# A change to a kernel

A Trainium2 kernel in raw Bass. Each change is traced through the code before it is run; then its result is given, and at the end why.

## The inputs

From the reference program:

~~~python
kernel_name = 'mk_adaln_d1_jaxref_r4_66d669'
~~~

The reference program's inputs, by name, type and shape:

~~~text
L0_attn_hidden_states: float32 [16, 512, 256]
L0_attn_Wq: float32 [256, 256]
L0_attn_bq: float32 [256]
L0_attn_Wk: float32 [256, 256]
L0_attn_bk: float32 [256]
L0_attn_Wv: float32 [256, 256]
L0_attn_bv: float32 [256]
L0_attn_dist_emb: float32 [511, 16]
L0_attn_Wo: float32 [256, 256]
L0_attn_bo: float32 [256]
L0_attn_ln_gamma: float32 [256]
L0_attn_ln_beta: float32 [256]
L0_ffn_w_router: float32 [8, 256]
L0_ffn_b_router: float32 [8]
L0_ffn_w_experts: float32 [8, 256, 256]
L0_ffn_b_experts: float32 [8, 256]
L0_c: float32 [16, 256]
L0_wmod: float32 [256, 1536]
~~~

## The kernel

This version passes the check below. Parts that the changes do not touch are left out, as marked.

~~~python
from contextlib import ExitStack
import concourse.bass as bass
from concourse import mybir
F32 = mybir.dt.float32
BF16 = mybir.dt.bfloat16
U32 = mybir.dt.uint32
ALU = mybir.AluOpType
ACT = mybir.ActivationFunctionType
P = 128
NB, S, E = 16, 512, 256
H = 16
D = E // H
M = 256
KC = E // P
TT = S // P
NE = 8
# ... lines 17 to 25 left out
GB = P // H
# ... lines 27 to 30 left out
NT = S // TB
# ... lines 32 to 34 left out
SA, CA1, GAG, GAB, SB, CB1, GB_ = range(7)
NMOD = 7
def later(engine, semaphore, value):
    if isinstance(value, int) and value <= 0:
        return
    engine.wait_ge(semaphore, value)
# ... lines 41 to 50 left out
def modulation(nc, ins, mod_d, tab_d):
    ctx = ExitStack()
    with ctx:
        def sb(name, shape, dt=F32):
            return ctx.enter_context(nc.sbuf_tensor(name, shape, dt))
        def sem(name):
            return ctx.enter_context(nc.semaphore(name))
# ... lines 58 to 87 left out
        with nc.Block() as block:
# ... lines 89 to 102 left out
            def _(act_e):
                act_e.wait_ge(loaded, 64)
                nc.scalar.activation(en[:], cT[:], ACT.Exp, scale=-1.0).then_inc(exp_done, 1)
# ... lines 106 to 114 left out
            def _(dve):
# ... lines 116 to 127 left out
                nc.vector.tensor_tensor(act[:], cT[:], rec[:], ALU.mult).then_inc(silu_done, 1)
# ... lines 129 to 135 left out
                nc.vector.tensor_tensor(parts[:, 2, :], res[:], parts[:, 1, :], ALU.subtract).then_inc(table_done, 1)
# ... lines 137 to 152 left out
                nc.vector.tensor_tensor(mod[:, GAB, :], gate[:, 0, :], beta[:], ALU.mult).then_inc(mod_done, 1)
# ... lines 154 to 160 left out
def projections(nc, ins, mod_d, h_d, qs_d, ks_d, qf_d, v_d, nb=NB):
    ctx = ExitStack()
    with ctx:
        def sb(name, shape, dt=F32):
            return ctx.enter_context(nc.sbuf_tensor(name, shape, dt))
        def ps(name, shape):
            return ctx.enter_context(nc.psum_tensor(name, shape, F32))
        def sem(name):
            return ctx.enter_context(nc.semaphore(name))
# ... lines 170 to 173 left out
        ident = sb("a_ident", [P, P])
        x = sb("a_x", [P, 2, TT, E])
        md = sb("a_mod", [P, 2, 2, E])
# ... lines 177 to 189 left out
        pT = ps("a_pT", [P, KC, S])
        pQ = ps("a_pQ", [P, 2, KC, S])
        pV = ps("a_pV", [P, TT, E])
        w_loaded = sem("a_w_loaded")
        ident_zero = sem("a_ident_zero")
        ident_done = sem("a_ident_done")
        x_loaded = [sem(f"a_x_loaded{u}") for u in range(2)]
        root_in = sem("a_root_in")
# ... lines 198 to 217 left out
        with nc.Block() as block:
            @block.sync
            def _(sp):
                for i, name in enumerate(("wq", "wk")):
                    sp.dma_start(wqk[:, i], ins[name].rearrange("(k p) n -> p k n", p=P)).then_inc(w_loaded, 16)
                    sp.dma_start(bqk[:, i], ins["b" + name[1]]).then_inc(w_loaded, 16)
                sp.dma_start(wv[:], ins["wv"].rearrange("(k p) n -> p k n", p=P)).then_inc(w_loaded, 16)
                sp.dma_start(bv[:], ins["bv"].partition_broadcast(P)).then_inc(w_loaded, 16)
                def store(pair, u):
                    b = 2 * pair + u
                    g, b8 = b // GB, b % GB
                    sp.wait_ge(h_done, b + 1)
                    sp.dma_start(h_v[b], h[:, u]).then_inc(h_stored[u], 16)
                    sp.wait_ge(vs_done, b + 1)
                    sp.dma_start(v_d[b], vs[:, u].rearrange("p h t d -> p (h t d)")).then_inc(v_stored[u], 16)
                    for i, dsts in enumerate((((qs_d, CW), (qf_d, S)), ((ks_d, CW),))):
                        sp.wait_ge(part0_done, 2 * b + i + 1)
                        sp.wait_ge(part1_done, 2 * b + i + 1)
                        sp.wait_ge(part2_done, 2 * b + i + 1)
                        for (dst, w), s, c in ((dw, s, c) for dw in dsts for s in range(3) for c in range(KC)):
                                to = dst[g, :, b8, s * D + c * (D // KC):s * D + (c + 1) * (D // KC), :, :]
                                sp.dma_start(to.rearrange("n d h w -> (d h) n w"),
                                             part[:, u, i, s, c, :].rearrange("p (n w) -> p n w", w=w)
                                             ).then_inc(q_stored[u], 16)
# ... lines 242 to 244 left out
                for u in range(2):
                    sp.wait_ge(h_stored[u], 16 * (nb // 2))
                    sp.wait_ge(v_stored[u], 16 * (nb // 2))
                    sp.wait_ge(q_stored[u], 16 * 18 * (nb // 2))
            @block.gpsimd
            def _(pool):
                def load(pair, u):
                    b = 2 * pair + u
                    later(pool, h_done, b - 1)
                    pool.dma_start(x[:, u], x_v[b]).then_inc(x_loaded[u], 16)
                    pool.dma_start(md[:, u], mod_d[b, SA:CA1 + 1, :].partition_broadcast(P)).then_inc(x_loaded[u], 16)
                load(0, 0)
                load(0, 1)
                nc.gpsimd.memset(ident[:], 0.0).then_inc(ident_zero, 1)
                pool.wait_ge(ident_zero, 1)
                nc.gpsimd.affine_select(out=ident[:], in_=ident[:], compare_op=ALU.not_equal, fill=1.0,
                                        base=0, pattern=[[-1, P]], channel_multiplier=1).then_inc(ident_done, 1)
                def modulate(pair, u):
# ... lines 263 to 266 left out
                    nc.gpsimd.tensor_tensor(h[:, u], xn[:, u], md[:, u, 1:2, :].to_broadcast([P, TT, E]),
                                            ALU.mult).then_inc(h_step, 1)
                    pool.wait_ge(h_step, b + 1)
                    nc.gpsimd.tensor_tensor(h[:, u], h[:, u], md[:, u, 0:1, :].to_broadcast([P, TT, E]),
                                            ALU.add).then_inc(h_done, 1)
# ... lines 272 to 281 left out
            def _(pe):
                pe.wait_ge(ident_done, 1)
                pe.wait_ge(w_loaded, 96)
# ... lines 285 to 311 left out
                def project(pair, u, more=True):
                    make_qk(pair, u)
                    if more:
                        turn(*((pair, 1) if u == 0 else (pair + 1, 0)))
                    make_v(pair, u)
# ... lines 317 to 325 left out
            def _(act):
                act.wait_ge(w_loaded, 96)
                def take_root(pair, u):
                    b = 2 * pair + u
                    act.wait_ge(root_in, b + 1)
                    nc.scalar.activation(root[:, u], var[:, u], ACT.Sqrt).then_inc(root_out, 1)
                def empty(pair, u):
                    b = 2 * pair + u
                    act.wait_ge(tr_done, b + 1)
                    later(act, v_done, b - 1)
                    nc.scalar.activation(hT[:, u], pT[:], ACT.Copy).then_inc(hT_done, 1)
                def split(pair, u, more=True, more_roots=True):
                    b = 2 * pair + u
                    for i in range(2):
# ... lines 340 to 342 left out
                        for c in range(KC):
                            last = nc.scalar.activation(q32[:, i, c, :], pQ[:, i, c, :], ACT.Identity,
                                                        bias=bqk[:, i, c:c + 1])
# ... lines 346 to 348 left out
                        nc.scalar.activation(part[:, u, i, 0], q32[:, i], ACT.Copy).then_inc(part0_done, 1)
                    if more:
                        empty(*((pair, 1) if u == 0 else (pair + 1, 0)))
                    for i in range(2):
# ... lines 353 to 355 left out
                        nc.scalar.activation(part[:, u, i, 1], rest[:, i], ACT.Copy).then_inc(part1_done, 1)
# ... lines 357 to 367 left out
            def _(dve):
                dve.wait_ge(w_loaded, 96)
                NSTEP = 7
                def normalise(pair, u):
# ... lines 372 to 387 left out
                    nc.vector.tensor_scalar_add(var[:, u], mv[:, u, :, 1], EPS_LN).then_inc(root_in, 1)
# ... lines 389 to 423 left out
def distances(nc, tab_d, qs_d, ks_d, r_d, ng=NG):
    ctx = ExitStack()
    with ctx:
        def sb(name, shape, dt=F32):
            return ctx.enter_context(nc.sbuf_tensor(name, shape, dt))
        def sem(name):
            return ctx.enter_context(nc.semaphore(name))
# ... lines 431 to 454 left out
        NCOL = ng * NT
# ... lines 456 to 461 left out
        with nc.Block() as block:
            @block.gpsimd
            def _(pool):
                def load_win(col, base, lc):
                    later(pool, q_units, NU * (NT * (col - 1) + lc + 1))
                    pool.dma_start(win[lc][:], tab_d[:, bass.ds(base + lc * TB, WIN)]).then_inc(win_loaded[lc], 16)
# ... lines 468 to 481 left out
                def base(col):
# ... lines 483 to 490 left out
                for tile in range(NTILE):
                    col, lc = tile // NT, tile % NT
                    more = col + 1 < NCOL
# ... lines 494 to 507 left out
            def _(pe):
# ... lines 509 to 530 left out
                def column(col, last=False):
                    for lc in range(NT):
                        more = not (last and lc == NT - 1)
# ... lines 534 to 542 left out
            def _(act):
# ... lines 544 to 549 left out
                def fill(col, lc):
                    tile = NT * col + lc
                    for n in range(NU):
# ... lines 553 to 556 left out
                        nc.scalar.activation(r[lc % 2][:, :, n * KR:(n + 1) * KR], pk[n % 2][:].rearrange("p r l -> p l r"),
                                             ACT.Copy).then_inc(k_out, 1)
# ... lines 559 to 570 left out
            def _(dve):
                def column(col, last=False):
                    for lc in range(NT):
                        tile = NT * col + lc
                        dve.wait_ge(k_out, NU * (tile + 1))
                        for n in range(NU):
                            dve.wait_ge(q_units, NU * tile + n + 1)
                            part = r[lc % 2][:, n * QL:(n + 1) * QL, :]
                            nc.vector.tensor_tensor(part, pq[n % 2][:], part, ALU.add).then_inc(q_added, 1)
                columns(dve, column)
            @block.sync
            def _(sp):
                def store(g, tile, u):
                    UP = NU // NP
                    for p in range(NP):
                        sp.wait_ge(q_added, NU * (g * NT * NT + tile) + UP * (p + 1))
                        part = TB // NP
                        to = r_d[g][tile // NT, :, bass.ds(tile % NT * TB * TB + p * part * TB, part * TB)]
                        sp.dma_start(to, r[u][:, p * part:(p + 1) * part, :].rearrange("n l r -> n (l r)")
                                     ).then_inc(r_stored[u][p], 16)
# ... lines 591 to 597 left out
def attention(nc, qf_d, ks_d, v_d, r_d, cT_d, nb=NB):
    ctx = ExitStack()
    with ctx:
        def sb(name, shape, dt=F32):
            return ctx.enter_context(nc.sbuf_tensor(name, shape, dt))
        def ps(name, shape):
            return ctx.enter_context(nc.psum_tensor(name, shape, F32))
        def sem(name):
            return ctx.enter_context(nc.semaphore(name))
        GH = 4
        CT = P // GH
        U = 2 * GH
        RR = 4
        RING = 2
# ... lines 612 to 615 left out
        ident = sb("t_ident", [P, P])
# ... lines 617 to 634 left out
        ident_done = sem("t_ident_done")
# ... lines 636 to 665 left out
        with nc.Block() as block:
            @block.gpsimd
            def _(pool):
                nc.gpsimd.memset(vx[:], 1.0).then_inc(ident_zero, 1)
                nc.gpsimd.memset(ident[:], 0.0).then_inc(ident_zero, 1)
                pool.wait_ge(ident_zero, 2)
                nc.gpsimd.affine_select(out=ident[:], in_=ident[:], compare_op=ALU.not_equal, fill=1.0,
                                        base=0, pattern=[[-1, P]], channel_multiplier=1).then_inc(ident_done, 1)
                def subtract(n, j, t):
                    pool.wait_ge(added, TT * n + t + 1)
                    nc.gpsimd.tensor_scalar(neg[:, j % RING, t, :], neg[:, j % RING, t, :],
                                            low[:, j % RING, t:t + 1], None, ALU.subtract).then_inc(pool_sub, 1)
                def copy_v(step, k):
                    G = 2 * step + k
# ... lines 680 to 682 left out
                def widen(G):
                    pool.wait_ge(inverted, G + 1)
                    later(pool, spread, G)
                    nc.gpsimd.tensor_copy(wide[:], inv[:].rearrange("p t j -> p (t j)").unsqueeze(2)
                                          .to_broadcast([P, GT, CT])).then_inc(widened, 1)
# ... lines 688 to 700 left out
            def _(sp):
# ... lines 702 to 706 left out
                def load_v(b, k):
                    G = BG * b + k
# ... lines 709 to 712 left out
                def store(b, k):
                    sp.wait_ge(scaled, BG * b + k + 1)
                    for j in range(GH):
                        row = (GH * k + j) * D
                        sp.dma_start(cT_d[b, row:row + D, :], out[j * CT:j * CT + D, k % 2, :]
                                     ).then_inc(ctx_stored[k % 2], 16)
# ... lines 719 to 728 left out
                for g in range(NG):
                    first, last = g * GB // 2, (g + 1) * GB // 2 - 1
# ... lines 731 to 742 left out
            def _(pe):
                pe.wait_ge(ident_done, 1)
# ... lines 745 to 771 left out
                def sums(G, par):
                    pe.wait_ge(emptied, G + 1)
                    later(pe, scaled, G)
                    for t in range(TT):
                        last = nc.tensor.transpose(p_i[:, t * P:(t + 1) * P], cs[:, par, t * P:(t + 1) * P], ident[:])
                    last.then_inc(summed, 1)
# ... lines 778 to 783 left out
                def head(step, j):
                    n = U * step + j
                    fixed = isinstance(n, int)
                    for t in range(TT):
                        k = TT * j + t
                        nxt = n + (t + 1) // TT
# ... lines 790 to 793 left out
                        G = 2 * step + k // GT - 1
                        if k % GT in (6, 10, 14) and (not fixed or 0 <= G < NGR):
                            weigh(G, (k // GT - 1) % 2, (k % GT - 6) // 4)
                        G = 2 * step + k // GT - 2
# ... lines 798 to 818 left out
            def _(dve):
                def add(n, j, t, step):
# ... lines 821 to 830 left out
                def invert(G):
                    dve.wait_ge(summed, G + 1)
                    sums = p_i[:].rearrange("p (t j w) -> p t j w", j=GH, w=CT)[:, :, :, D]
                    nc.vector.reciprocal(inv[:], sums).then_inc(inverted, 1)
                def scale(G, par, stores):
                    dve.wait_ge(spread, G + 1)
                    later(dve, ctx_stored[par], STORE * stores)
                    nc.vector.tensor_tensor(out[:, par, :], cs[:, par, :], p_i[:], ALU.mult).then_inc(scaled, 1)
                def head(step, j):
                    n = U * step + j
                    fixed = isinstance(n, int)
                    for t in range(TT):
# ... lines 843 to 845 left out
                        G = 2 * step + k // GT - 2
# ... lines 847 to 852 left out
            def _(act):
                def subtract(n, j, t):
                    act.wait_ge(added, TT * n + t + 1)
                    nc.scalar.activation(neg[:, j % RING, t, :], neg[:, j % RING, t, :], ACT.Identity,
                                         bias=low[:, j % RING, t:t + 1], scale=-1.0).then_inc(act_sub, 1)
                def exp(n, j, half, G):
# ... lines 859 to 862 left out
                    nc.scalar.activation(to, p_t[half][:], ACT.Exp, scale=(1.0 if half else -1.0)).then_inc(exped, 1)
                def empty(G, par):
                    act.wait_ge(weighed, TT * (G + 1))
                    later(act, scaled, G - 1)
                    nc.scalar.activation(cs[:, par, :], p_c[:], ACT.Copy).then_inc(emptied, 1)
                def head(step, j):
                    n = U * step + j
                    fixed = isinstance(n, int)
                    if not fixed or n < NH:
                        subtract(n, j, 2)
                    if not fixed or 1 <= n <= NH:
                        exp(n - 1, (j - 1) % U, 1, 2 * step + (j - 1) // GH)
                    if not fixed or n < NH:
                        subtract(n, j, 3)
                        exp(n, j, 0, 2 * step + j // GH)
                    if j % GH == GH - 1 and (not fixed or 7 <= n):
                        empty(2 * step + j // GH - 1, (j // GH - 1) % 2)
                pieces = [(qa, qf_d, run) for run in A_RUNS] + [(kb, ks_d, run) for run in B_RUNS]
                def load(b, piece):
                    u = b % 2
                    g, b8 = b // GB, b % GB
                    tensor, src, (row, stored, rows) = pieces[piece]
                    act.dma_start(tensor[row:row + rows, :, bass.ds(u * H, H), :].rearrange("r n h w -> r n (h w)"),
                                  src[g, :, b8, stored:stored + rows, :, :].rearrange("n r h w -> r n (h w)")
                                  ).then_inc(batch_loaded, 16)
                def batch(b, last=False):
                    for s in range(H // U):
                        for j in range(U):
                            head(H // U * b + s, j)
                            piece, rest = divmod(U * s + j, 2)
                            if piece < len(pieces) and not rest and not last:
                                if piece == 0:
                                    later(act, scored, TT * H * b)
                                load(b + 1, piece)
                for piece in range(len(pieces)):
                    load(0, piece)
                batch(0)
                for b in range(1, nb - 1):
                    batch(b)
                batch(nb - 1, last=True)
                for j in range(GH):
                    head(NH // U, j)
def experts(nc, ins, mod_d, h_d, cT_d, out, nb=NB):
    ctx = ExitStack()
    with ctx:
        def sb(name, shape, dt=F32):
            return ctx.enter_context(nc.sbuf_tensor(name, shape, dt))
        def ps(name, shape):
            return ctx.enter_context(nc.psum_tensor(name, shape, F32))
# ... lines 912 to 924 stand in the diff
        md = sb("e_mod", [P, 2, 4, E])
        gb = sb("e_gb", [P, 2, E])
        cT = sb("e_cT", [P, 2, KC, S])
        hb = sb("e_hb", [P, 2, TT, E])
        xb = sb("e_xb", [P, 2, TT, E])
        a = sb("e_a", [P, TT, E])
# ... lines 931 to 937 left out
        x1 = sb("e_x1", [P, 2, TT, E])
        h2 = sb("e_h2", [P, TT, E])
        h2T = sb("e_h2T", [P, 2, KC, S])
        lg = sb("e_logits", [P, TT, NE])
        best = sb("e_best", [P, TT, NE])
        at = sb("e_at", [P, TT, NE], U32)
        atf = sb("e_atf", [P, TT, NE])
# ... lines 945 to 951 stand in the diff
        y = sb("e_y", [P, 2, TT, E])
        pT = ps("e_pT", [P, KC, S])
# ... lines 954 to 966 stand in the diff
        attn_done = sem("e_attn_done")
        sums_done = sem("e_sums_done")
        a_done = sem("e_a_done")
        step = sem("e_step")
        root_in = sem("e_root_in")
        root_out = sem("e_root_out")
        x1_done = sem("e_x1_done")
        h2_done = sem("e_h2_done")
        h2_turned = sem("e_h2_turned")
        h2T_out = sem("e_h2T_out")
        routed = sem("e_routed")
        r_step = sem("e_r_step")
        mask_done = sem("e_mask_done")
        mask_turned = sem("e_mask_turned")
        mT_out = sem("e_mT_out")
        bias_done = sem("e_bias_done")
# ... lines 983 to 991 stand in the diff
        y_stored = [sem(f"e_y_stored{u}") for u in range(2)]
# ... lines 993 to 1012 stand in the diff
                    sp.dma_start(h[:, u], h_v[b]).then_inc(in_loaded[u], 16)
# ... lines 1014 to 1209 stand in the diff
                        count[0] += 1
                        instruction.then_inc(step, 1)
                        dve.wait_ge(step, NSTEP * (2 * b + i) + count[0])
                    def root_of():
                        dve.wait_ge(root_out, 2 * b + i + 1)
                    for t in range(TT):
# ... lines 1216 to 1221 left out
                    nc.vector.tensor_scalar_add(var[:], mv[:, :, 1], eps).then_inc(root_in, 1)
                    inverse_root(nc, then, inv[:], var[:], root_of, root[:], tmp[:])
                    between()
                    for t in range(TT):
                        last = nc.vector.scalar_tensor_tensor(an[:, t, :], src[:, t, :], mv[:, t, 0:1], factor,
                                                              ALU.subtract, ALU.mult)
                    then(last)
                    free()
                    for t in range(TT):
                        last = nc.vector.scalar_tensor_tensor(dst[:, t, :], an[:, t, :], inv[:, t:t + 1], term(t),
# ... lines 1232 to 1253 stand in the diff
                        instruction.then_inc(r_step, 1)
                        dve.wait_ge(r_step, 1 + 7 * b + count[0])
                    dve.wait_ge(routed, b + 1)
                    then(nc.vector.tensor_tensor(lg[:], pR, br[:].unsqueeze(1).to_broadcast([P, TT, NE]), ALU.add))
                    nc.vector.memset(tmp[:], 0.0)
                    for t in range(TT):
                        last = nc.vector.max(best[:, t, :], lg[:, t, :])
                    then(last)
                    nc.vector.memset(tmp[:], 0.0)
                    for t in range(TT):
                        last = nc.vector.max_index(at[:, t, :], best[:, t, :], lg[:, t, :])
                    then(last)
                    then(nc.vector.tensor_copy(atf[:], at[:]))
                    num = number[:].unsqueeze(1).to_broadcast([P, TT, NE])
# ... lines 1268 to 1313 stand in the diff
    mod_d = scratch("mod_scratch", [NB, NMOD, E])
    tab_d = scratch("table_scratch", [ROWS, TAB], BF16)
    h_d = scratch("h_scratch", [NB, S, E])
    v_d = scratch("v_scratch", [NB, P, H, TT, D])
    qs_d = scratch("q_chunks_scratch", [NG, NC, GB, SD, H, CW], BF16)
    ks_d = scratch("k_chunks_scratch", [NG, NC, GB, SD, H, CW], BF16)
    qf_d = scratch("q_rows_scratch", [NG, 1, GB, SD, H, S], BF16)
    cT_d = scratch("ctx_scratch", [NB, E, S])
    r_d = [scratch(f"r{g}_scratch", [NT, P, RPITCH]) for g in range(NG)]
    modulation(nc, ins, mod_d, tab_d)
    projections(nc, ins, mod_d, h_d, qs_d, ks_d, qf_d, v_d)
    distances(nc, tab_d, qs_d, ks_d, r_d)
    attention(nc, qf_d, ks_d, v_d, r_d, cT_d)
    experts(nc, ins, mod_d, h_d, cT_d, out)
def kernel(**inputs):
# ... lines 1329 to 1336 left out
    arrays = {
# ... lines 1338 to 1341 left out
        "wv": attn("Wv"), "bv": attn("bv"), "wo": attn("Wo"), "bo": attn("bo"),
        "wr": a["L0_ffn_w_router"].T, "br": a["L0_ffn_b_router"],
        "we": a["L0_ffn_w_experts"].transpose(2, 0, 1).reshape(E, NE * E), "be": a["L0_ffn_b_experts"],
    }
    nc = bacc.Bacc("TRN2", target_bir_lowering=False, num_devices=1)
    maps, ins = {}, {}
    for name, array in arrays.items():
        array = np.ascontiguousarray(array)
        maps["in_" + name] = array
        ins[name] = nc.dram_tensor("in_" + name, array.shape, mybir.dt.from_np(array.dtype), kind="ExternalInput").ap()
    out = nc.dram_tensor("out_x", (NB, S, E), F32, kind="ExternalOutput").ap()
    program(nc, ins, out)
    return run_bass_kernel_spmd(nc, [maps], core_ids=[0]).results[0]["out_x"]
~~~

## The check

Each version is built for the chip and then run in the instruction-level simulator with its race detector on. The run must end, and the outputs must be finite and agree with the reference within bounds. A version can fail by a data race, a semaphore race, a deadlock, NaN or inf, wrong values, a read of memory that it has not written, or a refusal by the build. The simulator fills memory that was never written with NaN and refuses most reads of bytes that still belong to an earlier tile.

## Change 1, to the kernel above

~~~diff
--- before.py
+++ after.py
@@ -912,13 +912,20 @@
         def sem(name):
             return ctx.enter_context(nc.semaphore(name))
         EP = NE // 2
+        NV = EP - 1
+        SEG = 32
+        BR = 3 * SEG
         ident = sb("e_ident", [P, P])
+        identb = sb("e_identb", [P, P], BF16)
         wo = sb("e_wo", [P, KC, E])
         bo = sb("e_bo", [P, E])
         wr = sb("e_wr", [P, KC, NE])
         br = sb("e_br", [P, NE])
         we = sb("e_we", [P, KC, NE * E])
-        be = sb("e_be", [NE, E])
+        be = sb("e_be", [BR, E])
+        be_rest = sb("e_be_rest", [BR, E])
+        be_part = sb("e_be_part", [BR, 3, E], BF16)
+        bias = sb("e_bias", [BR, E], BF16)
         number = sb("e_number", [P, NE])
         h = sb("e_h", [P, 2, TT, E])
         x = sb("e_x", [P, 2, TT, E])
@@ -945,7 +952,8 @@
         first = sb("e_first", [P, TT, NE])
         second = sb("e_second", [P, TT, NE])
         mask = sb("e_mask", [P, 2, TT, NE])
-        mT = sb("e_maskT", [NE, TT, P])
+        mask3 = sb("e_mask3", [P, 2, TT, 3, SEG], BF16)
+        mT = sb("e_maskT", [BR, TT, P], BF16)
         even = sb("e_even", [P, 2, TT, E])
         odd = sb("e_odd", [P, 2, TT, E])
         last_two = sb("e_last_two", [P, 2, TT, 2, E])
@@ -954,13 +962,19 @@
         pA = ps("e_pA", [P, TT, E])
         pX = [ps(f"e_pX{i}", [P, 2, E]) for i in range(EP)]
         pR = pT[:, 0, 0:TT * NE].rearrange("p (t e) -> p t e", t=TT)
-        pM = pT[0:NE, 1, :].rearrange("e (t p) -> e t p", t=TT)
+        pM = pT[0:BR, 1, 0:S // 2].bitcast(BF16).rearrange("e (t p) -> e t p", t=TT)
         ident_zero = sem("e_ident_zero")
+        ident_step = sem("e_ident_step")
         ident_done = sem("e_ident_done")
+        be_zero = sem("e_be_zero")
+        be_loaded = sem("e_be_loaded")
+        be_step = sem("e_be_step")
+        be_done = sem("e_be_done")
+        mask_zero = sem("e_mask_zero")
         wo_loaded = sem("e_wo_loaded")
         bo_loaded = sem("e_bo_loaded")
         w_loaded = sem("e_w_loaded")
-        NW = 16 * 5
+        NW = 16 * 4
         ctx_loaded = [sem(f"e_ctx_loaded{u}") for u in range(2)]
         in_loaded = [sem(f"e_in_loaded{u}") for u in range(2)]
         gb_loaded = [sem(f"e_gb_loaded{u}") for u in range(2)]
@@ -983,9 +997,9 @@
         bias_out = sem("e_bias_out")
         x_unit = sem("e_x_unit")
         even_step = sem("e_even_step")
+        odd_first = sem("e_odd_first")
         odd_step = sem("e_odd_step")
         last_two_done = sem("e_last_two_done")
-        NV = EP - 1
         NY = 4
         y_step = sem("e_y_step")
         y_done = sem("e_y_done")
@@ -993,20 +1007,11 @@
         x_v = ins["x"].rearrange("b (p t) e -> b p t e", t=TT)
         h_v = h_d.rearrange("b (p t) e -> b p t e", t=TT)
         out_v = out.rearrange("b (p t) e -> b p t e", t=TT)
-        def batches(engine, before, each, after):
-            before()
-            for u in range(2):
-                each(0, u)
-            for pair in range(1, nb // 2 - 1):
-                for u in range(2):
-                    each(pair, u)
-            each(nb // 2 - 1, 0)
-            after()
         with nc.Block() as block:
             @block.sync
             def _(sp):
-                def load(pair, u):
-                    b = 2 * pair + u
+                def load(b):
+                    u = b % 2
                     later(sp, attn_done, b - 1)
                     sp.dma_start(cT[:, u], cT_d[b].rearrange("(k p) l -> p k l", p=P)).then_inc(ctx_loaded[u], 16)
                     later(sp, sums_done, 2 * (b - 1))
@@ -1014,196 +1019,224 @@
                     sp.dma_start(x[:, u], x_v[b]).then_inc(in_loaded[u], 16)
                     later(sp, h2_done, b - 1)
                     sp.dma_start(md[:, u], mod_d[b, GAG:CB1 + 1, :].partition_broadcast(P)).then_inc(in_loaded[u], 16)
-                def load_gate(pair, u):
-                    b = 2 * pair + u
-                    later(sp, y_done, b - 1)
-                    sp.dma_start(gb[:, u], mod_d[b, GB_, :].partition_broadcast(P)).then_inc(gb_loaded[u], 16)
                 sp.dma_start(wo[:], ins["wo"].rearrange("(k p) n -> p k n", p=P)).then_inc(wo_loaded, 16)
                 sp.dma_start(bo[:], ins["bo"].partition_broadcast(P)).then_inc(bo_loaded, 16)
-                load(0, 0)
+                load(0)
                 sp.dma_start(wr[:], ins["wr"].rearrange("(k p) n -> p k n", p=P)).then_inc(w_loaded, 16)
                 sp.dma_start(br[:], ins["br"].partition_broadcast(P)).then_inc(w_loaded, 16)
-                sp.dma_start(be[:], ins["be"]).then_inc(w_loaded, 16)
+                sp.wait_ge(be_zero, 1)
+                for s in range(3):
+                    sp.dma_start(be[s * SEG:s * SEG + NE, :], ins["be"]).then_inc(be_loaded, 16)
                 for k in range(KC):
                     sp.dma_start(we[:, k, :], ins["we"][k * P:(k + 1) * P, :]).then_inc(w_loaded, 16)
-                load(0, 1)
-                load_gate(0, 0)
-                load_gate(0, 1)
-                for pair in range(1, nb // 2):
-                    for u in range(2):
-                        load(pair, u)
-                        load_gate(pair, u)
+                load(1)
+                for b in range(2, nb):
+                    load(b)
             @block.gpsimd
             def _(pool):
                 nc.gpsimd.memset(ident[:], 0.0).then_inc(ident_zero, 1)
+                nc.gpsimd.memset(be[:], 0.0).then_inc(be_zero, 1)
+                nc.gpsimd.memset(mask3[:], 0.0).then_inc(mask_zero, 1)
                 pool.wait_ge(ident_zero, 1)
                 nc.gpsimd.affine_select(out=ident[:], in_=ident[:], compare_op=ALU.not_equal, fill=1.0,
-                                        base=0, pattern=[[-1, P]], channel_multiplier=1).then_inc(ident_done, 1)
+                                        base=0, pattern=[[-1, P]], channel_multiplier=1).then_inc(ident_step, 1)
+                pool.wait_ge(ident_step, 1)
+                nc.gpsimd.tensor_copy(identb[:], ident[:]).then_inc(ident_done, 1)
                 pool.wait_ge(bo_loaded, 16)
-                def sums(pair, u):
-                    b = 2 * pair + u
-                    pool.wait_ge(in_loaded[u], 48 * (pair + 1))
+                def sums(b):
+                    u = b % 2
+                    pool.wait_ge(in_loaded[u], 48 * (b // 2 + 1))
                     later(pool, a_done, b - 1)
                     later(pool, x1_done, b - 1)
-                    nc.gpsimd.tensor_tensor(hb[:, u], h[:, u], bo[:].unsqueeze(1).to_broadcast([P, TT, E]), ALU.add
-                                            ).then_inc(sums_done, 1)
-                    nc.gpsimd.tensor_tensor(xb[:, u], x[:, u], md[:, u, 1:2, :].to_broadcast([P, TT, E]), ALU.add).then_inc(sums_done, 1)
-                def finish(pair, u):
-                    b = 2 * pair + u
-                    pool.wait_ge(even_step, TT * NV * (b + 1))
-                    pool.wait_ge(odd_step, TT * NV * (b + 1))
-                    pool.wait_ge(last_two_done, TT * (b + 1))
-                    pool.wait_ge(gb_loaded[u], 16 * (pair + 1))
-                    later(pool, y_stored[u], 16 * pair)
-                    nc.gpsimd.tensor_tensor(y[:, u], even[:, u], odd[:, u], ALU.add).then_inc(y_step, 1)
+                    for t in range(TT):
+                        last = nc.gpsimd.tensor_tensor(hb[:, u, t, :], h[:, u, t, :], bo[:], ALU.add)
+                    last.then_inc(sums_done, 1)
+                    for t in range(TT):
+                        last = nc.gpsimd.tensor_tensor(xb[:, u, t, :], x[:, u, t, :], md[:, u, 1, :], ALU.add)
+                    last.then_inc(sums_done, 1)
+                def finish(b, t):
+                    u, tile = b % 2, TT * b + t
+                    pool.wait_ge(even_step, NV * (tile + 1))
+                    pool.wait_ge(odd_step, (NV - 1) * (tile + 1))
+                    pool.wait_ge(last_two_done, tile + 1)
+                    if t == 0:
+                        pool.wait_ge(gb_loaded[u], 16 * (b // 2 + 1))
+                        later(pool, y_stored[u], 16 * (b // 2))
+                    nc.gpsimd.tensor_tensor(y[:, u, t, :], even[:, u, t, :], odd[:, u, t, :], ALU.add).then_inc(y_step, 1)
                     for i in range(2):
-                        pool.wait_ge(y_step, NY * b + i + 1)
-                        nc.gpsimd.tensor_tensor(y[:, u], y[:, u], last_two[:, u, :, i, :], ALU.add).then_inc(y_step, 1)
-                    pool.wait_ge(y_step, NY * b + 3)
-                    nc.gpsimd.tensor_tensor(y[:, u], y[:, u], gb[:, u:u + 1, :].to_broadcast([P, TT, E]), ALU.mult
-                                            ).then_inc(y_step, 1)
-                    pool.wait_ge(y_step, NY * (b + 1))
-                    nc.gpsimd.tensor_tensor(y[:, u], y[:, u], x1[:, u], ALU.add).then_inc(y_done, 1)
-                    pool.wait_ge(y_done, b + 1)
+                        pool.wait_ge(y_step, NY * tile + i + 1)
+                        nc.gpsimd.tensor_tensor(y[:, u, t, :], y[:, u, t, :], last_two[:, u, t, i, :], ALU.add
+                                                ).then_inc(y_step, 1)
+                    pool.wait_ge(y_step, NY * tile + 3)
+                    nc.gpsimd.tensor_tensor(y[:, u, t, :], y[:, u, t, :], gb[:, u, :], ALU.mult).then_inc(y_step, 1)
+                    pool.wait_ge(y_step, NY * (tile + 1))
+                    nc.gpsimd.tensor_tensor(y[:, u, t, :], y[:, u, t, :], x1[:, u, t, :], ALU.add).then_inc(y_done, 1)
+                def store(b):
+                    u = b % 2
+                    pool.wait_ge(y_done, TT * (b + 1))
                     pool.dma_start(out_v[b], y[:, u]).then_inc(y_stored[u], 16)
-                def before():
-                    sums(0, 0)
-                    sums(0, 1)
-                def each(pair, u):
-                    if not isinstance(pair, int) or 2 * pair + u + 2 < nb:
-                        sums(pair + 1, u)
-                    finish(pair, u)
-                batches(pool, before, each, lambda: finish(nb // 2 - 1, 1))
+                    if b + 2 < nb:
+                        pool.dma_start(gb[:, u], mod_d[b + 2, GB_, :].partition_broadcast(P)).then_inc(gb_loaded[u], 16)
+                for u in range(2):
+                    pool.dma_start(gb[:, u], mod_d[u, GB_, :].partition_broadcast(P)).then_inc(gb_loaded[u], 16)
+                sums(0)
+                sums(1)
+                for b in range(nb):
+                    for t in range(TT - 1):
+                        finish(b, t)
+                    if b + 2 < nb:
+                        sums(b + 2)
+                    finish(b, TT - 1)
+                    store(b)
                 for u in range(2):
                     pool.wait_ge(y_stored[u], 16 * (nb // 2))
             @block.tensor
             def _(pe):
                 pe.wait_ge(ident_done, 1)
                 pe.wait_ge(wo_loaded, 16)
-                def project(pair, u):
-                    b = 2 * pair + u
-                    pe.wait_ge(ctx_loaded[u], 16 * (pair + 1))
-                    later(pe, bias_out, b)
+                def project(b):
+                    u = b % 2
+                    pe.wait_ge(ctx_loaded[u], 16 * (b // 2 + 1))
+                    later(pe, bias_out, b - 1)
                     for t in range(TT):
                         for k in range(KC):
                             last = nc.tensor.matmul(pA[:, t, :], cT[:, u, k, t * P:(t + 1) * P], wo[:, k, :],
                                                     start=(k == 0), stop=(k == KC - 1))
                     last.then_inc(attn_done, 1)
-                def turn_h2(pair, u):
-                    pe.wait_ge(h2_done, 2 * pair + u + 1)
-                    later(pe, mT_out, 2 * pair + u)
+                def turn_h2(b):
+                    pe.wait_ge(h2_done, b + 1)
+                    later(pe, mT_out, b)
                     for t in range(TT):
                         for c in range(KC):
                             last = nc.tensor.transpose(pT[:, c, t * P:(t + 1) * P], h2[:, t, c * P:(c + 1) * P], ident[:])
                     last.then_inc(h2_turned, 1)
-                def route(pair, u):
-                    pe.wait_ge(h2T_out, 2 * pair + u + 1)
+                def route(b):
+                    u = b % 2
+                    pe.wait_ge(h2T_out, b + 1)
                     for t in range(TT):
                         for k in range(KC):
                             last = nc.tensor.matmul(pR[:, t, :], h2T[:, u, k, t * P:(t + 1) * P], wr[:, k, :],
                                                     start=(k == 0), stop=(k == KC - 1))
                     last.then_inc(routed, 1)
-                def turn_mask(pair, u):
-                    pe.wait_ge(mask_done, 2 * pair + u + 1)
-                    for t in range(TT):
-                        last = nc.tensor.transpose(pM[:, t, :], mask[:, u, t, :], ident[:])
+                def turn_mask(b):
+                    pe.wait_ge(mask_done, b + 1)
+                    for t in range(TT):
+                        last = nc.tensor.transpose(pM[:, t, :], mask3[:, b % 2, t].rearrange("p s e -> p (s e)"), identb[:])
                     last.then_inc(mask_turned, 1)
-                def biases(pair, u):
-                    b = 2 * pair + u
+                def biases(b):
                     pe.wait_ge(mT_out, b + 1)
-                    pe.wait_ge(a_done, b + 1)
-                    for t in range(TT):
-                        last = nc.tensor.matmul(pA[:, t, :], mT[:, t, :], be[:], start=True, stop=True)
+                    pe.wait_ge(a_done, min(b + 2, nb))
+                    for t in range(TT):
+                        last = nc.tensor.matmul(pA[:, t, :], mT[:, t, :], bias[:], start=True, stop=True)
                     last.then_inc(bias_done, 1)
-                def expert(pair, u, t, first, last_n):
-                    b = 2 * pair + u
+                def expert(b, t, first, last_n):
+                    u = b % 2
                     for n in range(first, last_n):
-                        before = TT * b + t - 1
+                        before = TT * b + t
                         if n < NV:
-                            later(pe, even_step, NV * before + n + 1)
-                            later(pe, odd_step, NV * before + n + 1)
+                            later(pe, even_step, NV * (before - 1) + n + 1)
+                        if n == 0:
+                            later(pe, odd_first, before)
+                        elif n < NV:
+                            later(pe, odd_step, (NV - 1) * (before - 1) + n)
                         else:
-                            later(pe, last_two_done, before + 1)
+                            later(pe, last_two_done, before)
                         for k in range(KC):
                             last = nc.tensor.matmul(pX[n][:], h2T[:, u, k, t * P:(t + 1) * P],
                                                     we[:, k, n * 2 * E:(n + 1) * 2 * E], start=(k == 0), stop=(k == KC - 1))
                         last.then_inc(x_unit, 1)
-                def before():
-                    project(0, 0)
-                    pe.wait_ge(w_loaded, NW)
-                    turn_h2(0, 0)
-                    route(0, 0)
-                def body(pair, u, more=True):
-                    nxt = (pair, 1) if u == 0 else (pair + 1, 0)
-                    turn_mask(pair, u)
-                    expert(pair, u, 0, 0, 1)
-                    biases(pair, u)
-                    expert(pair, u, 0, 1, 2)
+                project(0)
+                pe.wait_ge(w_loaded, NW)
+                turn_h2(0)
+                route(0)
+                for b in range(nb):
+                    more = b + 1 < nb
                     if more:
-                        project(*nxt)
-                    expert(pair, u, 0, 2, EP)
-                    expert(pair, u, 1, 0, EP)
-                    expert(pair, u, 2, 0, EP)
+                        project(b + 1)
+                    turn_mask(b)
+                    expert(b, 0, 0, 1)
+                    if b == 0:
+                        pe.wait_ge(be_done, 3)
+                    biases(b)
+                    expert(b, 0, 1, EP)
+                    expert(b, 1, 0, EP)
+                    expert(b, 2, 0, EP)
                     if more:
-                        turn_h2(*nxt)
-                    expert(pair, u, 3, 0, 1)
+                        turn_h2(b + 1)
+                    expert(b, 3, 0, 1)
                     if more:
-                        route(*nxt)
-                    expert(pair, u, 3, 1, EP)
-                def each(pair, u):
-                    body(pair, u)
-                def after():
-                    body(nb // 2 - 1, 1, more=False)
-                batches(pe, before, each, after)
+                        route(b + 1)
+                    expert(b, 3, 1, EP)
             @block.scalar
             def _(act):
-                def take_root(pair, u, i):
-                    act.wait_ge(root_in, 2 * (2 * pair + u) + i + 1)
+                def take_root(b, i):
+                    act.wait_ge(root_in, 2 * b + i + 1)
                     nc.scalar.activation(root[:], var[:], ACT.Sqrt).then_inc(root_out, 1)
-                def empty(pair, u):
-                    b = 2 * pair + u
+                def empty(b):
                     act.wait_ge(h2_turned, b + 1)
                     later(act, x_unit, TT * EP * (b - 1))
-                    nc.scalar.activation(h2T[:, u], pT[:], ACT.Copy).then_inc(h2T_out, 1)
-                def take_last_two(pair, u, t):
-                    b = 2 * pair + u
+                    nc.scalar.activation(h2T[:, b % 2], pT[:], ACT.Copy).then_inc(h2T_out, 1)
+                def take_mask(b):
+                    act.wait_ge(mask_turned, b + 1)
+                    later(act, bias_done, b)
+                    nc.scalar.activation(mT[:], pM, ACT.Copy).then_inc(mT_out, 1)
+                def take_bias(b):
+                    act.wait_ge(bias_done, b + 1)
+                    nc.scalar.activation(even[:, b % 2], pA[:], ACT.Copy).then_inc(bias_out, 1)
+                def take_first_odd(b, t):
+                    u = b % 2
                     if t == 0:
-                        later(act, y_done, b - 1)
+                        later(act, y_done, TT * (b - 1))
+                    act.wait_ge(x_unit, EP * (TT * b + t) + 1)
+                    nc.scalar.activation(odd[:, u, t, :], pX[0][:, 1, :], ACT.Copy,
+                                         scale=mask[:, u, t, 1:2]).then_inc(odd_first, 1)
+                def take_last_two(b, t):
+                    u = b % 2
                     act.wait_ge(x_unit, EP * (TT * b + t + 1))
                     for i in range(2):
                         last = nc.scalar.activation(last_two[:, u, t, i, :], pX[EP - 1][:, i, :], ACT.Copy,
                                                     scale=mask[:, u, t, NE - 2 + i:NE - 1 + i])
                     last.then_inc(last_two_done, 1)
-                def body(pair, u, more=True):
-                    b = 2 * pair + u
-                    nxt = (pair, 1) if u == 0 else (pair + 1, 0)
-                    act.wait_ge(mask_turned, b + 1)
-                    later(act, bias_done, b)
-                    nc.scalar.activation(mT[:], pM, ACT.Copy).then_inc(mT_out, 1)
-                    act.wait_ge(bias_done, b + 1)
-                    later(act, y_step, NY * (b - 2) + 1)
-                    nc.scalar.activation(even[:, u], pA[:], ACT.Copy).then_inc(bias_out, 1)
+                take_root(0, 0)
+                take_root(0, 1)
+                empty(0)
+                for b in range(nb):
+                    more = b + 1 < nb
+                    take_mask(b)
+                    take_first_odd(b, 0)
                     if more:
-                        take_root(*nxt, 0)
-                    take_last_two(pair, u, 0)
-                    take_last_two(pair, u, 1)
+                        take_root(b + 1, 0)
+                    take_bias(b)
+                    take_last_two(b, 0)
+                    take_first_odd(b, 1)
                     if more:
-                        take_root(*nxt, 1)
-                    take_last_two(pair, u, 2)
+                        take_root(b + 1, 1)
+                    take_last_two(b, 1)
+                    take_first_odd(b, 2)
+                    take_last_two(b, 2)
                     if more:
-                        empty(*nxt)
-                    take_last_two(pair, u, 3)
-                def before():
-                    take_root(0, 0, 0)
-                    take_root(0, 0, 1)
-                    empty(0, 0)
-                batches(act, before, body, lambda: body(nb // 2 - 1, 1, more=False))
+                        empty(b + 1)
+                    take_first_odd(b, 3)
+                    take_last_two(b, 3)
             @block.vector
             def _(dve):
                 NSTEP = 8
                 for e in range(NE):
                     last = nc.vector.memset(number[:, e:e + 1], float(e))
                 last.then_inc(r_step, 1)
+                def split_biases():
+                    dve.wait_ge(be_loaded, 48)
+                    nc.vector.tensor_copy(be_part[:, 0], be[:]).then_inc(be_step, 1)
+                    dve.wait_ge(be_step, 1)
+                    nc.vector.tensor_tensor(be_rest[:], be[:], be_part[:, 0], ALU.subtract).then_inc(be_step, 1)
+                    dve.wait_ge(be_step, 2)
+                    nc.vector.tensor_copy(be_part[:, 1], be_rest[:]).then_inc(be_step, 1)
+                    dve.wait_ge(be_step, 3)
+                    nc.vector.tensor_tensor(be_part[:, 2], be_rest[:], be_part[:, 1], ALU.subtract).then_inc(be_step, 1)
+                    dve.wait_ge(be_step, 4)
+                    for s in range(3):
+                        rows = slice(s * SEG, (s + 1) * SEG)
+                        nc.vector.tensor_copy(bias[rows, :], be_part[rows, s]).then_inc(be_done, 1)
                 def normalise(src, factor, term, dst, eps, b, i, free, between=lambda: None):
                     count = [0]
                     def then(instruction):
@@ -1232,22 +1265,22 @@
                                                               ALU.mult, ALU.add)
                     assert count[0] == NSTEP
                     return last
-                def attn_norm(pair, u, between=lambda: None):
-                    b = 2 * pair + u
+                def attn_norm(b, between=lambda: None):
+                    u = b % 2
                     dve.wait_ge(attn_done, b + 1)
                     dve.wait_ge(sums_done, 2 * (b + 1))
                     later(dve, h2_done, b)
                     nc.vector.tensor_tensor(a[:], pA[:], hb[:, u], ALU.add).then_inc(a_done, 1)
                     dve.wait_ge(a_done, b + 1)
                     normalise(a, md[:, u, 0, :], lambda t: xb[:, u, t, :], x1[:, u], EPS_ATTN, b, 0,
-                              lambda: later(dve, y_done, b - 1), between).then_inc(x1_done, 1)
-                def x1_norm(pair, u):
-                    b = 2 * pair + u
+                              lambda: later(dve, y_done, TT * (b - 1)), between).then_inc(x1_done, 1)
+                def x1_norm(b, between=lambda: None):
+                    u = b % 2
                     dve.wait_ge(x1_done, b + 1)
                     normalise(x1[:, u], md[:, u, 3, :], lambda t: md[:, u, 2, :], h2, EPS_LN, b, 1,
-                              lambda: later(dve, h2_turned, b)).then_inc(h2_done, 1)
-                def route(pair, u):
-                    b = 2 * pair + u
+                              lambda: later(dve, h2_turned, b), between).then_inc(h2_done, 1)
+                def route(b):
+                    u = b % 2
                     count = [0]
                     def then(instruction):
                         count[0] += 1
@@ -1268,46 +1301,45 @@
                     then(nc.vector.tensor_tensor(first[:], num, atf[:, :, 0:1].to_broadcast([P, TT, NE]), ALU.is_equal))
                     then(nc.vector.tensor_tensor(second[:], num, atf[:, :, 1:2].to_broadcast([P, TT, NE]), ALU.is_equal))
                     then(nc.vector.tensor_tensor(mask[:, u], first[:], second[:], ALU.add))
-                    dve.sem_inc(mask_done, 1)
-                def combine(pair, u, t, first=0, last_n=NV):
-                    b = 2 * pair + u
+                    nc.vector.tensor_copy(mask3[:, u, :, :, 0:NE], mask[:, u].unsqueeze(2).to_broadcast([P, TT, 3, NE])
+                                          ).then_inc(mask_done, 1)
+                def combine(b, t, first=0, last_n=NV):
+                    u, tile = b % 2, TT * b + t
                     if t == 0 and first == 0:
                         dve.wait_ge(bias_out, b + 1)
-                        later(dve, y_step, NY * (b - 2) + 1)
                     for n in range(first, last_n):
-                        tile = TT * b + t
                         dve.wait_ge(x_unit, EP * tile + n + 1)
                         m = mask[:, u, t, :]
                         if n:
                             dve.wait_ge(even_step, NV * tile + n)
+                        else:
+                            dve.wait_ge(odd_first, tile + 1)
                         nc.vector.scalar_tensor_tensor(even[:, u, t, :], pX[n][:, 0, :], m[:, 2 * n:2 * n + 1],
                                                        even[:, u, t, :], ALU.mult, ALU.add).then_inc(even_step, 1)
                         if n:
-                            dve.wait_ge(odd_step, NV * tile + n)
+                            if n > 1:
+                                dve.wait_ge(odd_step, (NV - 1) * tile + n - 1)
                             nc.vector.scalar_tensor_tensor(odd[:, u, t, :], pX[n][:, 1, :], m[:, 2 * n + 1:2 * n + 2],
                                                            odd[:, u, t, :], ALU.mult, ALU.add).then_inc(odd_step, 1)
-                        else:
-                            nc.vector.tensor_scalar(odd[:, u, t, :], pX[n][:, 1, :], m[:, 1:2], None, ALU.mult
-                                                    ).then_inc(odd_step, 1)
-                def before():
-                    attn_norm(0, 0)
-                    x1_norm(0, 0)
-                    dve.wait_ge(w_loaded, NW)
-                    route(0, 0)
-                def each(pair, u):
-                    nxt = (pair, 1) if u == 0 else (pair + 1, 0)
-                    combine(pair, u, 0, 0, 2)
-                    attn_norm(*nxt, lambda: combine(pair, u, 0, 2, NV))
-                    combine(pair, u, 1)
-                    x1_norm(*nxt)
-                    combine(pair, u, 2)
-                    combine(pair, u, 3, 0, 1)
-                    route(*nxt)
-                    combine(pair, u, 3, 1, NV)
-                def after():
-                    for t in range(TT):
-                        combine(nb // 2 - 1, 1, t)
-                batches(dve, before, each, after)
+                attn_norm(0)
+                x1_norm(0)
+                dve.wait_ge(w_loaded, NW)
+                dve.wait_ge(mask_zero, 1)
+                route(0)
+                split_biases()
+                for b in range(nb):
+                    more = b + 1 < nb
+                    if more:
+                        attn_norm(b + 1, lambda: combine(b, 0))
+                        x1_norm(b + 1, lambda: combine(b, 1))
+                    else:
+                        combine(b, 0)
+                        combine(b, 1)
+                    combine(b, 2)
+                    combine(b, 3, 0, 1)
+                    if more:
+                        route(b + 1)
+                    combine(b, 3, 1, NV)
 def program(nc, ins, out):
     def scratch(name, shape, dt=F32):
         return nc.dram_tensor(name, shape, dt, kind="Internal").ap()
~~~

### Trace

1. Hunks in order.
- Tensors: `identb`, `be` grown to [96, E], `be_rest`, `be_part`, `bias`, `mask3` [P,2,4,3,32] bf16, and `mT` [96,4,128] bf16.
- PSUM and semaphores: `pM` becomes a bf16 view of 96 partitions in bank 1 of `pT`. New semaphores are `ident_step`, `be_*`, `mask_zero` and `odd_first`. NW drops to 64.
- sync: `load(b)`, three `be` DMAs, and the gate load leaves.
- gpsimd: memsets, `identb` copy, per-tile `sums` and `finish`, `store` and `gb` prefetch.
- tensor: `project(b+1)` moves before the mask turn, with new waits on `a_done`, `bias_out` and `odd_first`.
- scalar: `take_first_odd`, and new positions for bias and roots.
- vector: `split_biases`, `mask3` copy, changed `combine` waits, and `between` in both norms.

2. Setup. Pool zeroes `ident`, `be` and `mask3`. SP waits `be_zero` 1, then writes rows 0:8, 32:40 and 64:72 of `be`. The DMAs that count on `w_loaded` are `wr`, `br` and two `we`: 4 × 16 = 64 = NW. `be_loaded` takes 48 and DVE waits 48, so no partial count matters. `identb` is copied after `ident_step`; PE waits `ident_done` 1, which covers both identities.

3. Are all 96 rows of `bias` defined? Memset then DMA defines `be[0:96]`. `be_step` counts 1, 2, 3, 4 around copy, subtract, copy, subtract, with a wait after each. Three copies take rows 32s..32s+31 from part s, start partitions 0, 32 and 64. Rows 8..31 of each segment hold zero. PE waits `be_done` 3 before the first `biases`. The three bf16 parts add up to the fp32 bias, as the second residue fits bf16.

4. Mask path. `then(mask)` waits its own `r_step` (count 7, matching `7 * b`), then the copy fills `mask3[:, u, :, :, 0:NE]`, shape [P,4,3,8] from a broadcast of [P,4,1,8]. The padding comes from the pool memset, ordered by DVE's `mask_zero` wait. The transpose takes [128,96] bf16 with a bf16 identity and writes [96,128] bf16. Does it hit the two-byte PSUM hazard? The Trainium skill's PSUM page says such a transpose writes pairs as words and is right where runs are even and 4-byte aligned: 128 elements, offsets 256 bytes apart, so each lands properly. Four t fill 1024 bytes, which equals 256 fp32 columns. ScalarE may read bf16 there. Values 0 and 1 are exact. The matmul has K=96, both operands bf16, fp32 output.

5. `pT` reuse. `turn_mask(b)` writes bank 1 after `mask_done` b+1, which follows `routed`, which follows `h2T_out` b+1. `turn_h2(b+1)` waits `mT_out` b+1, after ScalarE read `pM` and after DVE read `pR`. Nothing overlaps in bank 0 or bank 1.

6. `pA`, now shared in a new order. First trip: `project(1)` calls `later(pe, bias_out, 0)`, no wait. Could it overwrite `pA` before `attn_norm(0)` reads it? PE earlier passed `h2_done` 1 in `turn_h2(0)`, and h2 comes after `a_done` 1. Then `biases(0)` waits `a_done` 2, so `attn_norm(1)` has read. Middle, b=7: `project(8)` waits `bias_out` 7, meaning `take_bias(6)` has read, and `biases(6)` had waited `a_done` 8, covering the read of batch 7. `biases(7)` waits `a_done` 9. Last, b=15: no project, and `min(17,16)` = 16 is reachable. ScalarE's and DVE's reads of `pA` are also separated by these PE writes.

7. `pX[0]` is [P,2,256] fp32, exactly one bank, now read by ScalarE (half 1) and DVE (half 0). The PSUM page makes read against read a collision too. Is it guarded? For n=0 DVE executes `dve.wait_ge(odd_first, tile + 1)`, after ScalarE's read. PE rewriting it for tile T waits `even_step` 3(T-1)+1 and `odd_first` T. For n=1 and n=2 it waits `odd_step` 2(T-1)+n, exactly that unit's odd result; n=3 waits `last_two_done` T.

8. `odd` counts. Tile T, n=1: `odd` was written by ScalarE, and the n=0 wait covers it. n=2 waits `odd_step` 2T+1. `finish` waits 2(T+1) and `even_step` 3(T+1), matching the increments.

9. Removed waits before rewriting `even`, `odd` and `last_two`. `take_first_odd(b,0)` waits `y_done` 4(b-1), all four tiles of batch b-2, and stands before `take_bias` and `take_last_two` in the FIFO. DVE touches `even` only after `bias_out` b+1. `x1` is rewritten for b after `y_done` 4(b-1), as well. The mask slot for batch b+1 is rewritten after `y_done` 4b, which includes `last_two_done` for b-1; `mask3` was turned before `bias_out` of b-1.

10. Pool. Each tile adds four to `y_step` and one to `y_done`; the waits 4T+1, 4T+2, 4T+3 and 4T+4 match. `store(b)` waits `y_done` 4(b+1), so `gb[u]` has been read before its prefetch. Per slot only one gate DMA and one store are open. Slot rewrite at t=0 waits 16(b//2). The end waits 128 for 8 stores per slot. `sums` puts its increment on the last of four operations; a core finishes its share of one before the next, and the reader's partitions are covered when all cores finish the last. `sums(b)` waits `a_done` and `x1_done` b-1, guarding `hb` and `xb`.

11. Deadlock, middle trip b. DVE `attn_norm(b+1)` needs `attn_done` b+2, from PE's first act in the trip, and `sums(b+1)`, issued in pool trip b-1 after `finish(b-1,2)`. ScalarE takes mask, odd(b,0), root(b+1,0), then bias(b). Besides `y_done` 4(b-1), odd(b,0) needs only `expert(b,0,0,1)`, which precedes `biases`. The root needs DVE statistics, not the bias. Then `combine(b,0)` obtains the bias. ScalarE odd(b,1) needs PE tile 1 n=0, freed by `combine(b,0)`; root(b+1,1) follows DVE's x1; `combine(b,1)` comes after that root, with odd(b,1) already done. There is no cycle so far.

12. Second half. PE finishes expert tile 2 with last_two(b,1) and `combine(b,1)` done, then turns h2. ScalarE does last_two(b,2), `empty(b+1)`, odd(b,3). DVE's `combine(b,3,0,1)` waits odd(b,3), PE issues `expert(b,3,0,1)` before `route(b+1)`, and DVE then routes. `empty(b+1)` waits `x_unit` 16b, so h2T's old slot is free. x1's free wait, `y_done` 4b, needs `finish(b-1,3)`; the preceding `sums(b+1)` needs `x1_done` b and loads gated by `h2_done` b, all past. The last trip omits roots and emptying consistently on all three engines.

13. Space. Growth is under 4 KiB and visible tensors form roughly 140 KiB with a few left out, far from the limit. PSUM stays 2+2+4 banks. Lines 931 to 937 and 1216 to 1221 are left out; the changed counts do not depend on them beyond NSTEP, whose assertion remains.

14. Forecast: no fault was found. The riskiest new access is ScalarE's read of the `pX[0]` half beside DVE's, closed by `dve.wait_ge(odd_first, tile + 1)`; next is early `project(b+1)` into `pA`, closed by `pe.wait_ge(a_done, min(b + 2, nb))` together with `bias_out`. A pass is expected, the residual risk lying in the bf16 view of PSUM and the builder's view of it.

Verdict before the run: it passes the check (chance of passing: 87 in 100).

### Result

The version passed the check. It also gave the right result on a Trainium2 chip.

## Why change 1 passed

A near version failed with a data race:

~~~text
PsumBankConflict: PSUM bank conflict (core 0): DVE READ(e_pX0) and the earlier Activation READ(e_pX0) both use PSUM bank 4, partitions 0-31, and nothing orders them: the earlier instruction is Activation instruction #2079 and engine DVE is only synchronized with Activation instructions through #2076.
Prior Instruction I-37723 : ACT Activation wait:S[e_x_unit]>=9 out=[dt.float32@e_odd_set+512:[[2048, 128], [1, 256]]] in=[dt.float32@e_pX0_set+256:[[512, 128], [1, 256]], 0, dt.float32@e_mask_set+17:[[64, 128], [1, 1]], 0] func=ActivationFunctionType.Copy  update:S[e_odd_first]++1
[cut]
~~~

From that version to this one:

~~~diff
--- before.py
+++ after.py
@@ -1031,6 +1031,4 @@
                     sp.dma_start(we[:, k, :], ins["we"][k * P:(k + 1) * P, :]).then_inc(w_loaded, 16)
                 load(1)
-                for u in range(2):
-                    sp.dma_start(gb[:, u], mod_d[u, GB_, :].partition_broadcast(P)).then_inc(gb_loaded[u], 16)
                 for b in range(2, nb):
                     load(b)
@@ -1080,4 +1078,6 @@
                     if b + 2 < nb:
                         pool.dma_start(gb[:, u], mod_d[b + 2, GB_, :].partition_broadcast(P)).then_inc(gb_loaded[u], 16)
+                for u in range(2):
+                    pool.dma_start(gb[:, u], mod_d[u, GB_, :].partition_broadcast(P)).then_inc(gb_loaded[u], 16)
                 sums(0)
                 sums(1)
@@ -1313,10 +1313,10 @@
                         if n:
                             dve.wait_ge(even_step, NV * tile + n)
+                        else:
+                            dve.wait_ge(odd_first, tile + 1)
                         nc.vector.scalar_tensor_tensor(even[:, u, t, :], pX[n][:, 0, :], m[:, 2 * n:2 * n + 1],
                                                        even[:, u, t, :], ALU.mult, ALU.add).then_inc(even_step, 1)
                         if n:
-                            if n == 1:
-                                dve.wait_ge(odd_first, tile + 1)
-                            else:
+                            if n > 1:
                                 dve.wait_ge(odd_step, (NV - 1) * tile + n - 1)
                             nc.vector.scalar_tensor_tensor(odd[:, u, t, :], pX[n][:, 1, :], m[:, 2 * n + 1:2 * n + 2],
~~~

The tightest place is bank 4, `pX[0]`, one full bank. `take_first_odd` reads `pX[0][:, 1, :]` on ScalarE and `combine` reads `pX[0][:, 0, :]` on VectorE, both released by the same `x_unit` value. In the first unit of a tile, `dve.wait_ge(odd_first, tile + 1)` now stands before VectorE's first read, so ScalarE's read has completed.

The near version placed that wait under `if n == 1:`, after the n = 0 read and after the even read of n = 1. Its message names VectorE's read of `e_pX0` beside an Activation read waiting `e_x_unit` >= 9. With EP = 4, 9 = 4 × 2 + 1, so this is tile 2; `e_odd_set+512` and `e_mask_set+17` agree (2 × 256, 2 × 8 + 1). The partner is likely the n = 0 `scalar_tensor_tensor` of that tile.

The deciding rule is in the message and in the PSUM page of the Trainium skill: two engines may not use one bank and quadrant at once, even if both only read and the columns are disjoint.

PE's later write to the bank waits for `even_step` and `odd_first`. The moved gate loads do not touch this bank. The near version on the chip: not run.

The trace in hindsight. The forecast was right. Step 7 decided it: it named the read against read collision in `pX[0]` and closed it with the line the near version lacked there. The pass and the chip result settle the doubt of steps 4 and 14 over the bf16 view of PSUM, and the build accepts it. Step 13 recounts to 3,840 bytes of growth, under 4 KiB, and its total rested partly on left-out lines.

To carry over. When work on one PSUM bank and quadrant is split between ScalarE and VectorE, check that a wait orders the second engine's first access after the first engine's, even for reads of disjoint columns; a wait placed only before the shared SBUF output comes too late.
